# A change to a kernel

A Trainium2 kernel in raw Bass. Each change is traced through the code before it is run; then its result is given, and at the end why.

## The inputs

From the reference program:

~~~python
kernel_name = 'mk_gnn_preln_d1_gnn_r32_4bff94'
_drawn_inputs = setup_inputs
def setup_inputs(seed: int=0):
    np.random.seed(seed)
    _w = jnp.asarray
    def _rec_inputs():
        import jax
        import jax.numpy as jnp
        _gk = jax.random.key(seed)
        x = -1.686e-05 + 1 * jax.random.normal(jax.random.fold_in(_gk, 1), (3125, 160), jnp.float32)
        _s = jax.random.randint(jax.random.fold_in(_gk, 2), (25000,), 0, 3125, jnp.int32)
        _d = jax.random.randint(jax.random.fold_in(_gk, 3), (25000,), 0, 3125, jnp.int32)
        _loop = jnp.arange(3125, dtype=jnp.int32)
        src = jnp.concatenate([_s, _d, _loop])
        dst = jnp.concatenate([_d, _s, _loop])
        _o = jnp.argsort(dst, stable=True)
        src = src[_o]
        dst = dst[_o]
        edge_attr_4 = -0.000107899 + 1.00008 * jax.random.normal(jax.random.fold_in(_gk, 11), (53125, 4), jnp.float32)
        edge_attr_8 = jax.random.uniform(jax.random.fold_in(_gk, 12), (53125, 8), jnp.float32, 0.0, 1)
        return (x, src, dst, edge_attr_4, edge_attr_8)
    x, src, dst, edge_attr_4, edge_attr_8 = _rec_inputs()
    def _L0_gnn_setup():
        import jax, jax.numpy as jnp
        import numpy as np
        N = 50000
        E = 25000
        MUL0 = 64
        MUL1 = 32
        NB = 8
        HID = 64
        WNUM = MUL0 + MUL0 + MUL1 + MUL1
        D_IN = MUL0 + 3 * MUL1
        AVG_DEG = E / N
        key = jax.random.key(seed)
        ks = jax.random.split(key, 16)
        p = lambda i, s: jax.random.normal(ks[i], s, jnp.float32)
        return {'node_features': p(0, (N, D_IN)), 'edge_sh': p(1, (E, 4)), 'edge_embed': jax.random.uniform(ks[2], (E, NB), jnp.float32), 'W1_s': p(3, (MUL0, MUL0)), 'W1_v': p(4, (MUL1, MUL1)), 'fc_w1': p(5, (NB, HID)), 'fc_b1': jnp.zeros((HID,), jnp.float32), 'fc_w2': p(6, (HID, WNUM)) * 0.1, 'fc_b2': jnp.zeros((WNUM,), jnp.float32), 'W2_s': p(7, (96, 96)), 'W2_v': p(8, (96, MUL1)), 'Wsc_s': p(9, (MUL0, 96)), 'Wsc_v': p(10, (MUL1, MUL1)), 'edge_index': jax.random.randint(ks[11], (2, E), 0, N)}
    _L0_gnn_all = _L0_gnn_setup()
    _L0_gnn_in = {k: v for k, v in _L0_gnn_all.items() if k in ('W1_s', 'W1_v', 'fc_w1', 'fc_b1', 'fc_w2', 'fc_b2', 'W2_s', 'W2_v', 'Wsc_s', 'Wsc_v')}
    del _L0_gnn_all
    return {'x': x, 'src': src, 'dst': dst, 'edge_attr_4': edge_attr_4, 'edge_attr_8': edge_attr_8, 'L0_gnn_W1_s': _L0_gnn_in['W1_s'], 'L0_gnn_W1_v': _L0_gnn_in['W1_v'], 'L0_gnn_fc_w1': _L0_gnn_in['fc_w1'], 'L0_gnn_fc_b1': _L0_gnn_in['fc_b1'], 'L0_gnn_fc_w2': _L0_gnn_in['fc_w2'], 'L0_gnn_fc_b2': _L0_gnn_in['fc_b2'], 'L0_gnn_W2_s': _L0_gnn_in['W2_s'], 'L0_gnn_W2_v': _L0_gnn_in['W2_v'], 'L0_gnn_Wsc_s': _L0_gnn_in['Wsc_s'], 'L0_gnn_Wsc_v': _L0_gnn_in['Wsc_v']}
def setup_inputs(seed=0):
    import zlib
    import numpy as np
    out = dict(_drawn_inputs(seed))
    spreads = {'L0_gnn_fc_b1': (0.0, 0.1), 'L0_gnn_fc_b2': (0.0, 0.1)}
    factors = {}
    for name, (base, spread) in spreads.items():
        noise = np.random.default_rng([zlib.crc32(name.encode()), seed]).standard_normal(out[name].shape)
        drawn = base * np.exp(spread * noise) if base else spread * noise
        out[name] = jnp.asarray(drawn.astype(out[name].dtype))
    for name, factor in factors.items():
        out[name] = (out[name] * factor).astype(out[name].dtype)
    return out
~~~

## The kernel

This version passes the check below. Parts that the changes do not touch are left out, as marked.

~~~python
from contextlib import ExitStack
import concourse.bass as bass
from concourse import mybir
F32 = mybir.dt.float32
I32 = mybir.dt.int32
ALU = mybir.AluOpType
ACT = mybir.ActivationFunctionType
AX = mybir.AxisListType
N = 3125
E = 53125
D = 160
S0, V0, NC = 64, 32, 3
VD = V0 * NC
NB, HID, WN = 8, 64, 192
TE = 128
QT = 4
NQ = -(-E // (TE * QT))
NT = NQ * QT
EP = NT * TE
SLOTS = 4
NI = NQ // SLOTS
WIN = 12
AC = 4
NTN = 125
NN = N // NTN
WIDE = 112
G = 5
NG = NN // G
LEAD = 3
# ... lines 30 to 36 stand in the diff
HEAD_RAW = 3
assert NR % RG == 0
NS, ROWS = 6, 32
SLOW_FROM = NI - NS
NA, ACT_ROWS = 3, 18
ACT_FROM = NI - NA
LAST = E - (NT - 1) * TE
FETCHED = [((SLOW_FROM + m) * SLOTS + 1) * QT + QT - 1 for m in range(NS)] + [
    ((ACT_FROM + m) * SLOTS + 2) * QT + QT - 1 for m in range(NA)] + [NT - 1]
assert 0 < LAST <= ROWS and FETCHED[-1] == ((NI - 1) * SLOTS + SLOTS - 1) * QT + QT - 1
assert NI * SLOTS == NQ and NN * NTN == N and NG * G == NN and NI - LEAD == NN - 2
def build(nc, x, src_raw, src_t, src_q, dst_t, dst_q, sh_t, emb_t, w1s, w1v, fc1, fb1, fc2, fb2, w2s, w2v, wscs, wscv, out):
    ctx = ExitStack()
    with ctx:
        def sb(name, shape, dt=F32):
            return ctx.enter_context(nc.sbuf_tensor(name, shape, dt))
        def sem(name):
            return ctx.enter_context(nc.semaphore(name))
        x_flat = sb("x_sb", [NTN, NN * D])
        z_flat = sb("z_sb", [NTN, NN * D])
        hT_flat = sb("hT", [VD, NN * 2 * NTN])
# ... lines 58 to 65 stand in the diff
        emb = sb("emb", [128, SLOTS, 2 * TE])
        fb1_sb = sb("fb1_sb", [2 * HID, 1])
        fc2_sb = sb("fc2_sb", [2 * HID, 2, WN])
        fb2_sb = sb("fb2_sb", [128, WN])
        hid = sb("hid", [128, 2, 2, TE])
        src_sb = sb("src_sb", [128, NT], I32)
        raw_i = sb("raw_i", [128, NR], I32)
# ... lines 73 to 80 stand in the diff
        agg = sb("agg", [128, (N + WIN) * AC])
        ps = ctx.enter_context(nc.psum_tensor("ps", [128, 8, 512], F32))
        ident = sb("ident", [128, 128])
        w_tab = sb("w_tab", [VD, 128])
        eps = sb("eps", [128, 1])
        zero = sb("zero", [128, 1])
        slow = sb("slow", [128, NS + NA + 1, D])
        slow_i = sb("slow_i", [1, len(FETCHED) * TE], I32)
        raw_flat = sb("raw", [128, NR * D])
        raw = raw_flat.rearrange("p (r d) -> p r d", d=D)
# ... lines 91 to 94 left out
        table = nc.dram_tensor("table", [N, D], F32, kind="Internal").ap()
        agg_v = agg[:, 0:N * AC].rearrange("p (n c) -> p n c", c=AC)
        xv = x.rearrange("(t p) d -> p t d", p=NTN)
        tablev = table.rearrange("(t p) d -> p t d", p=NTN)
        def vec(ap):
            return ap.rearrange("p (m c) -> p c m", c=NC)
        tmp = ctx.enter_context(ExitStack())
        def sbt(name, shape, dt=F32):
            return tmp.enter_context(nc.sbuf_tensor(name, shape, dt))
# ... lines 104 to 117 left out
        spread = sbt("spread", [NQ, QT])
        qrow = sbt("qrow", [NQ, 1])
        early = sbt("early", [NQ, QT])
        most = sbt("most", [NQ, 1])
        widest = sbt("widest", [1, 1])
        s_x = [sem(f"s_x{g}") for g in range(NG)]
        s_raw = [sem(f"s_raw{g}") for g in range(NR // RG)]
        s_slow, s_src, s_rstat, s_rmv, s_rstd2, s_rinv = (sem("s_" + n) for n in ("slow", "src", "rstat", "rmv", "rstd2", "rinv"))
        s_idx, s_dq, s_wn, s_wo, s_oz = (sem("s_" + n) for n in ("idx", "dq", "wn", "wo", "oz"))
        s_pz, s_ident, s_iota, s_zero, s_cact, s_clear = (
            sem("s_" + n) for n in ("pz", "ident", "iota", "zero", "cact", "clear"))
        s_stat, s_std, s_rstd, s_z, s_hT, s_hTsb = (sem("s_" + n) for n in ("stat", "std", "rstd", "z", "hT", "hTsb"))
        s_tstat, s_rawi = sem("s_tstat"), sem("s_rawi")
        s_prod, s_sb, s_tabw, s_own, s_scaled, s_dve = (
            sem("s_" + n) for n in ("prod", "sb", "tabw", "own", "scaled", "dve"))
        s_mm, s_minb, s_row, s_base, s_spread, s_ones = (
            sem("s_" + n) for n in ("mm", "minb", "row", "base", "spread", "ones"))
        node_loads = [
            (w_s[0:S0, 0:S0], w1s), (w_s[0:S0, S0:], wscs),
            (w_v_in[:, 0, :], w1v.unsqueeze(1).broadcast_to([V0, NC, V0])),
            (w_v_in[:, 1, :], wscv.unsqueeze(1).broadcast_to([V0, NC, V0])),
        ]
        other_loads = [
# ... lines 141 to 147 stand in the diff
        def hT_ps(t):
            return ps[0:VD, t % 4, 0:2 * NTN].rearrange("p (a n) -> p a n", a=2)
        def prod_ps(t):
            return ps[0:NTN, 4 + (t // 2) % 3, 256 * (t % 2):256 * (t % 2) + S0 + 128]
        minb_ps, most_ps = ps[:, 7, 0:NT], ps[0:1, 3, 0:NQ]
        def pair_ps(k):
            return ps[0:NTN, 4 + k % 3, :].rearrange("p (t d) -> p t d", d=256)[:, :, 0:D]
        def node_sp(sp):
            sp.dma_start(raw_i[:, :], src_raw).then_inc(s_rawi, 16)
            for g in range(NG):
                for lo, hi in ((0, WIDE), (WIDE, NTN)):
                    sp.dma_start(x_sb[lo:hi, g * G:g * G + G, :], xv[lo:hi, g * G:g * G + G, :]).then_inc(s_x[g], 16)
# ... lines 160 to 162 left out
            for m, t in enumerate(FETCHED):
                sp.dma_start(slow_i[:, m * TE:m * TE + TE], src_q[t:t + 1, :]).then_inc(s_slow, 16)
            sp.dma_start(sh_sb[:, :, :], sh_t).then_inc(s_idx, 16)
            sp.wait_ge(s_oz, 1)
            for dst, w in other_loads:
                sp.dma_start(dst, w).then_inc(s_wo, 16)
            for t0, t1, pairs in stores:
                sp.wait_ge(s_sb, pairs)
                for lo, hi in ((0, WIDE), (WIDE, NTN)):
                    sp.dma_start(tablev[lo:hi, t0:t1, :], prod[lo:hi, t0:t1, :]).then_inc(s_tabw, 16)
            sp.wait_ge(s_spread, 1)
        def node_pool(pool):
            nc.gpsimd.memset(ident[:, :], 0.0).then_inc(s_ident, 1)
            pool.wait_ge(s_ident, 1)
            nc.gpsimd.affine_select(out=ident[:, :], in_=ident[:, :], compare_op=ALU.not_equal, fill=1.0, base=0,
                                    pattern=[[-1, 128]], channel_multiplier=1).then_inc(s_ident, 1)
            nc.gpsimd.iota(qrow[:, :], pattern=[[0, 1]], base=0, channel_multiplier=NTN,
# ... lines 180 to 186 stand in the diff
                           allow_small_or_imprecise_dtypes=True).then_inc(s_iota, 1)
            pool.wait_ge(s_rawi, 16)
            for r in range(NR):
                nc.gpsimd.indirect_dma_start(
                    raw[:, r, :], None, x,
                    bass.IndirectOffsetOnAxis(ap=raw_i[:, r:r + 1], axis=0)).then_inc(s_raw[r // RG], 16)
            pool.wait_ge(s_src, 16)
            pool.wait_ge(s_spread, 1)
        def node_act(act):
# ... lines 196 to 199 left out
            nc.scalar.copy(emb[:, :, :], zero[:, 0:1].unsqueeze(2).broadcast_to([128, SLOTS, 2 * TE]))
            act.wait_ge(s_own, 2)
            act.wait_ge(s_wn, 16 * len(node_loads))
            nc.scalar.activation(w_s[0:S0, :], w_s[0:S0, :], ACT.Copy, scale=S0 ** -0.5)
            for comp in range(NC):
                ins = nc.scalar.activation(w_tab[:, V0 * comp:V0 * (comp + 1)], w_v_in[:, 0, :], ACT.Copy,
                                           scale=own_c[:, comp:comp + 1])
            ins.then_inc(s_scaled, 1)
# ... lines 208 to 214 left out
            def clear(lo, hi):
                nc.scalar.copy(agg[:, lo:hi], zero[:, 0:1].broadcast_to([128, hi - lo])).then_inc(s_cact, 1)
# ... lines 217 to 238 left out
        def node_dve(dve):
            chain = [0]
            def link(ins):
                chain[0] += 1
                ins.then_inc(s_dve, 1)
# ... lines 244 to 248 left out
            def mean_and_variance(g):
                dve.wait_ge(s_tstat, g * G + G)
                for t in range(g * G, g * G + G):
                    ins = nc.vector.bn_aggr(meanvar[:, t, :], stats[:, t, :])
                ins.then_inc(s_stat, 1)
            def scale_and_bias(g):
# ... lines 255 to 257 left out
                nc.vector.scalar_tensor_tensor(nmr[:, sl], meanvar[:, sl, 0], -1.0, rstd[:, sl],
                                               ALU.mult, ALU.mult).then_inc(s_rstd, 1)
                dve.wait_ge(s_rstd, g + 1)
            def normalised(g):
                for t in range(g * G, g * G + G):
                    nc.vector.tensor_scalar(z_sb[:, t, :], x_sb[:, t, :], rstd[:, t:t + 1], nmr[:, t:t + 1],
                                            ALU.mult, ALU.add).then_inc(s_z, 1)
            def minima():
                dve.wait_ge(s_dq, 16)
                dve.wait_ge(s_iota, 1)
                nc.vector.tensor_reduce(dmax[:, :], dq[:, :, :], AX.X, ALU.max)
                link(nc.vector.tensor_reduce(dmin[:, :], dq[:, :, :], AX.X, ALU.min))
                link(nc.vector.scalar_tensor_tensor(early[:, :], dmin[:, :], -float(SLOTS),
                                                    qrow[:, :].broadcast_to([NQ, QT]), ALU.mult, ALU.add))
                nc.vector.tensor_tensor(spread[:, :], dmax[:, :], dmin[:, :], ALU.subtract)
                link(nc.vector.tensor_scalar(early[:, :], early[:, :], float(NTN * (SLOTS * (LEAD - 1) - 2)), float(WIN),
                                             ALU.is_gt, ALU.mult))
                link(nc.vector.tensor_tensor(spread[:, :], spread[:, :], early[:, :], ALU.add))
                nc.vector.tensor_tensor(diag[:, :, :], dmin[:, :].unsqueeze(1).broadcast_to([NQ, NQ, QT]),
                                        ident[0:NQ, 0:NQ].unsqueeze(2).broadcast_to([NQ, NQ, QT]), ALU.mult)
                nc.vector.tensor_reduce(most[:, :], spread[:, :], AX.X, ALU.max).then_inc(s_mm, 1)
            def output_weights():
                dve.wait_ge(s_wo, 16 * len(other_loads))
# ... lines 281 to 287 stand in the diff
                for r in range(g * RG, g * RG + RG):
                    nc.vector.bn_stats(raw_stats[:, r, :], raw[:, r, :]).then_inc(s_rstat, 1)
                dve.wait_ge(s_rstat, g * RG + RG)
                for r in range(g * RG, g * RG + RG):
                    ins = nc.vector.bn_aggr(raw_mv[:, r, :], raw_stats[:, r, :])
                ins.then_inc(s_rmv, 1)
            def raw_scale(g):
                sl = slice(g * RG, g * RG + RG)
                dve.wait_ge(s_rstd2, g + 1)
                nc.vector.reciprocal(raw_rstd[:, sl], raw_rstd[:, sl])
                nc.vector.tensor_copy(raw_mean[:, sl], raw_mv[:, sl, 0]).then_inc(s_rinv, 1)
            def windows():
                dve.wait_ge(s_idx, 32)
                dve.wait_ge(s_minb, 1)
                nc.vector.scalar_tensor_tensor(dstrel[:, 0:NT], dst_sb[:, :], float(WIN), minb_ps,
                                               ALU.add, ALU.subtract)
                nc.vector.tensor_scalar_add(base[:, :], minb_ps[0:1, :], -float(WIN)).then_inc(s_base, 1)
            def passes_needed():
                dve.wait_ge(s_row, 1)
                link(nc.vector.tensor_reduce(widest[:, :], most_ps, AX.X, ALU.max))
# ... lines 308 to 313 left out
            nc.vector.memset(ps[64:96, 0, 2 * TE:3 * TE], 0.0).then_inc(s_pz, 1)
# ... lines 315 to 317 left out
            nc.vector.memset(w_tab[:, V0 * NC:], 0.0).then_inc(s_own, 1)
# ... lines 319 to 344 left out
        def node_pe(pe):
# ... lines 346 to 371 left out
            nc.tensor.transpose(most_ps, most[:, :], ident[0:NQ, 0:NQ]).then_inc(s_row, 1)
# ... lines 373 to 377 left out
        gath = sb("gath", [128, SLOTS, QT, D])
        P = sb("P", [128, 2, QT, PC])
        hr = sb("hr", [128, D])
        hrT = sb("hrT", [VD, 2, TE])
        aggT = sb("aggT", [128, AC, NTN])
        hTt = sb("hTt", [VD, 2, NTN])
        gates = [sb(f"gates{k}", [NTN, V0]) for k in range(3)]
        xh = [sb(f"xh{k}", [NTN, D]) for k in range(3)]
        res = [sb(f"res{k}", [NTN, D]) for k in range(3)]
        p_emb = [sem(f"p_emb{h}") for h in range(SLOTS // 2)]
        p_gath = [sem(f"p_gath{u}") for u in range(SLOTS)]
        p_last = [sem(f"p_last{j}") for j in range(QT)]
        p_slow = [sem(f"p_slow{m}") for m in range(len(FETCHED))]
        p_hidps, p_hid, p_w, p_prod, p_S, p_out, p_agg, p_win = (
# ... lines 392 to 401 stand in the diff
        rawT_ps = ps[0:VD, 0, 2 * TE:4 * TE].rearrange("p (a n) -> p a n", a=2)
        raw_ps = ps[:, 0, 2 * TE:2 * TE + D]
        def landed(i, u):
            whole = (i + 1) * (16 * QT)
            if u == 1 and isinstance(i, int) and i >= SLOW_FROM:
                return whole - 16 * (i - SLOW_FROM + 1)
            if u == 2 and isinstance(i, int) and i >= ACT_FROM:
                return whole - 16 * (i - ACT_FROM + 1)
            if u < SLOTS - 1 or isinstance(i, int) and i < RAW_FROM:
# ... lines 411 to 414 left out
        def out_ps(u):
            return ps[:, 6 + u % 2, 0:QT * WIN * AC].rearrange("p (j n c) -> p j n c", j=QT, c=AC)
        def last_ps(j):
            lo = WIN * AC * (j % 2) * (j < 2)
            return ps[:, (2, 2, 3, 7)[j], lo:lo + WIN * AC].rearrange("p (n c) -> p n c", c=AC)
        o_ps = [ps[0:NTN, 7, 2 * TE:2 * TE + WN], ps[0:NTN, 1, 0:WN], ps[0:NTN, 0, 0:WN]]
        def of(t):
            return 0 if not isinstance(t, int) or t < NN - 2 else t - (NN - 3)
# ... lines 423 to 429 left out
        def passes():
            with nc.Block() as block:
                @block.sync
                def _(sp):
                    def embeddings(i, u):
                        q = i * SLOTS + u
                        if i > 0:
                            sp.wait_ge(p_hidps, q - SLOTS + 2)
                        sp.dma_start(emb[0:2 * NB, u:u + 2, :], emb_t[:, q * 2 * TE:(q + 2) * 2 * TE].rearrange(
                            "p (u e) -> p u e", u=2)).then_inc(p_emb[u // 2], 16)
                    def store(t):
                        sp.wait_ge(n_res, t + 1)
                        sp.dma_start(out[bass.ds(t * NTN, NTN), :], res[of(t)][:, :]).then_inc(n_out, 16)
                    def fetch(m, p, r):
                        sp.dma_start(slow[p:p + 1, m, :], table[bass.ds(r, 1), :]).then_inc(p_slow[m], 16)
# ... lines 445 to 474 left out
                def _(pool):
                    pool.wait_ge(s_tabw, TABLE_IN)
                    for q in range(NQ):
                        u = q % SLOTS
                        if q >= SLOTS:
                            pool.wait_ge(p_prod, q - SLOTS + 1)
                            pool.wait_ge(p_w, q - 1)
                        raw_tile = u == SLOTS - 1 and q // SLOTS >= RAW_FROM
                        slow_tile = u == 1 and q // SLOTS >= SLOW_FROM or u == 2 and q // SLOTS >= ACT_FROM
                        for j in range(QT - raw_tile - slow_tile):
                            t = q * QT + j
                            arrived = p_gath[u] if q < NQ - 1 else p_last[j]
                            nc.gpsimd.indirect_dma_start(
                                gath[:, u, j, :], None, table,
                                bass.IndirectOffsetOnAxis(ap=src_sb[:, t:t + 1], axis=0)).then_inc(arrived, 16)
                    for u in range(SLOTS):
                        pool.wait_ge(p_gath[u], landed(NI - 1 - u // (SLOTS - 1), u))
                    for j in range(QT - 1):
                        pool.wait_ge(p_last[j], 16)
                @block.scalar
                def _(act):
                    def node_columns(t, added):
                        act.wait_ge(p_agg, added)
# ... lines 498 to 501 left out
                        nc.scalar.copy(hTt.rearrange("p a n -> p (a n)"),
                                       hT_flat[:, bass.ds(t * (2 * NTN), 2 * NTN)]).then_inc(n_cols, 1)
                    def node_tile(t):
# ... lines 505 to 509 left out
                        nc.scalar.activation(res[k][:, 0:S0], o_ps[k][:, 0:S0], ACT.Silu).then_inc(n_act, 1)
                    def step(i, u, tile=None):
                        q = i * SLOTS + u
                        act.wait_ge(p_hidps, q + 1)
                        if not (isinstance(i, int) and q < 2):
                            act.wait_ge(p_w, q - 1)
                        ins = nc.scalar.activation(hid[:, u % 2, :, :].rearrange("p g e -> p (g e)"), hid_ps(u), ACT.Silu,
                                                   bias=fb1_sb[:, 0:1])
                        if i >= SLOW_FROM and u == 0:
                            act.wait_ge(p_slow[i - SLOW_FROM], 16 * TE)
                            act.wait_ge(p_prod, q - 2)
                            ins = nc.scalar.copy(gath[:, 1, QT - 1, :], slow[:, i - SLOW_FROM, :])
                        if i >= ACT_FROM and u == 1:
                            act.wait_ge(p_slow[NS + i - ACT_FROM], 16 * TE)
                            act.wait_ge(p_prod, q - 2)
                            ins = nc.scalar.copy(gath[:, 2, QT - 1, :], slow[:, NS + i - ACT_FROM, :])
                        if i >= RAW_TO and u == 2:
                            act.wait_ge(p_slow[NS + NA], 16 * LAST)
                            act.wait_ge(p_prod, q - 2)
                            ins = nc.scalar.copy(gath[:, SLOTS - 1, QT - 1, :], slow[:, NS + NA, :])
                        with_raw = RAW_FROM <= i < RAW_TO
                        if with_raw and u == 0:
                            ins = nc.scalar.copy(hrT[:, :, :], rawT_ps)
                        if with_raw and u == 2:
                            act.wait_ge(p_prod, q - 2)
                            ins = nc.scalar.copy(gath[:, SLOTS - 1, QT - 1, :], raw_ps)
                        ins.then_inc(p_hid, 1)
                        if isinstance(i, int) and i == 0 and u < 2:
                            act.wait_ge(p_prime, 2 * u + 2)
                        else:
                            act.wait_ge(p_prod, q - 1)
                        nc.scalar.copy(w_ps(u)[:, :, 0:WN],
                                       fb2_sb[:, :].unsqueeze(1).broadcast_to([128, QT, WN])).then_inc(p_seed, 1)
# ... lines 543 to 548 left out
                    rows = []
                    def fetch_rows(i, u):
# ... lines 551 to 561 left out
                        for n in range(n0 + ACT_ROWS * u // SLOTS, min(n0 + ACT_ROWS * (u + 1) // SLOTS, n1)):
                            m, p = NS + n // TE, n % TE
                            act.dma_start(slow[p:p + 1, m, :], table[bass.ds(rows[n - n0], 1), :]).then_inc(p_slow[m], 16)
                    def raw_std(g):
                        act.wait_ge(p_rmv, g - HEAD_RAW + 1)
                        sl = slice(g * RG, g * RG + RG)
                        nc.scalar.activation(raw_rstd[:, sl], raw_mv[:, sl, 1], ACT.Sqrt,
                                             bias=eps[:, 0:1]).then_inc(p_rstd, 1)
# ... lines 570 to 578 left out
                    node_columns(NN - 2, (NQ - 2) * QT)
                    node_tile(NN - 2)
                    node_tile(NN - 1)
                    act.wait_ge(n_res, NN)
                    act.dma_start(out[N - NTN + WIDE:N, :], res[2][WIDE:NTN, :]).then_inc(n_out, 16)
                @block.vector
                def _(dve):
                    nc.vector.tensor_scalar_add(dstrel[:, 0:NT], dstrel[:, 0:NT], -float(WIN))
                    nc.vector.tensor_scalar(base[:, :], base[:, :], float(WIN), float(N - 1),
                                            ALU.add, ALU.min).then_inc(p_win, 1)
# ... lines 589 to 636 stand in the diff
                            max_val=(N - 1) * AC, skip_runtime_bounds_check_because="base is clamped to [0, N)")[1]
                    def add_windows(q, u, cols, more=True, tile=None):
# ... lines 639 to 645 stand in the diff
                                dve.wait_ge(n_act, tile + 1)
                            if not (isinstance(q, int) and q == 0 and j == 0):
                                dve.wait_ge(p_agg, q * QT + j)
                            a = agg[:, bass.ds(cols[j], WIN * AC)]
                            nc.vector.tensor_tensor(a, out_ps(u)[:, j, :, :].rearrange("p n c -> p (n c)"), a,
                                                    ALU.add).then_inc(p_agg, 1)
                    def last_add(j, col):
                        dve.wait_ge(p_out, NQ + max(j, 1))
                        dve.wait_ge(p_agg, NT - QT + j)
                        a = agg[:, bass.ds(col, WIN * AC)]
                        nc.vector.tensor_tensor(a, last_ps(j).rearrange("p n c -> p (n c)"), a, ALU.add).then_inc(p_agg, 1)
                    def with_input(t):
                        if not (isinstance(t, int) and (t == 0 or of(t))):
                            dve.wait_ge(n_res, t)
                        nc.vector.scalar_tensor_tensor(xh[of(t)][:, :], z_flat[:, bass.ds(t * D, D)], 0.0,
                                                       x_flat[:, bass.ds(t * D, D)], ALU.max, ALU.add).then_inc(
                                                           n_xlast if of(t) else n_xh, 1)
                    def gated(t):
                        dve.wait_ge(n_act, t + 1)
                        g = gates[of(t)][:, :].unsqueeze(1).broadcast_to([NTN, NC, V0])
                        v = o_ps[of(t)][:, 96:192].rearrange("p (c m) -> p c m", c=NC)
                        nc.vector.tensor_tensor(vec(res[of(t)][:, S0:D]), v, g, ALU.mult).then_inc(n_gate, 1)
                    def residual(t):
# ... lines 669 to 674 left out
                        nc.vector.tensor_tensor(r, r, xh[of(t)][:, :], ALU.add).then_inc(n_res, 1)
                    def raw_moments(g):
                        dve.wait_ge(s_raw[g], 16 * RG)
                        for r in range(g * RG, g * RG + RG):
                            nc.vector.bn_stats(raw_stats[:, r, :], raw[:, r, :]).then_inc(p_rstat, 1)
                        dve.wait_ge(p_rstat, (g - HEAD_RAW + 1) * RG)
                        for r in range(g * RG, g * RG + RG):
                            ins = nc.vector.bn_aggr(raw_mv[:, r, :], raw_stats[:, r, :])
                        ins.then_inc(p_rmv, 1)
                    def raw_scale(g):
                        sl = slice(g * RG, g * RG + RG)
                        dve.wait_ge(p_rstd, g - HEAD_RAW + 1)
                        nc.vector.reciprocal(raw_rstd[:, sl], raw_rstd[:, sl])
                        nc.vector.tensor_copy(raw_mean[:, sl], raw_mv[:, sl, 0]).then_inc(p_rinv, 1)
                        dve.wait_ge(p_rinv, g - HEAD_RAW + 1)
                    def raw_rows(i):
                        r = i - RAW_FROM
                        nc.vector.tensor_tensor(hr[:, :], raw_flat[:, bass.ds(r * D, D)],
                                                raw_mean[:, bass.ds(r, 1)].broadcast_to([128, D]),
                                                ALU.subtract).then_inc(p_rsub, 1)
                        dve.wait_ge(p_rsub, r + 1)
                        nc.vector.scalar_tensor_tensor(hr[:, :], hr[:, :], 0.0,
                                                       raw_rstd[:, bass.ds(r, 1)].broadcast_to([128, D]),
                                                       ALU.max, ALU.mult).then_inc(p_rh, 1)
# ... lines 699 to 705 stand in the diff
                            if tile is not None and u == 0:
                                dve.wait_ge(n_cols, tile + 1)
                            if isinstance(i, int) and q == NQ - 1:
                                return last(tile, u, cols)
                            add_windows(q - 2, u, cols, tile=tile if u == 1 else None)
                        products(i, q, u)
                        if tile is not None:
                            if u == 1:
                                gated(tile)
                                with_input(tile)
                        if u == 0 and not (isinstance(i, int) and (i < RAW_FROM - 1 or i + 1 >= RAW_TO)):
                            if not (isinstance(i, int) and i < RAW_FROM):
                                dve.wait_ge(p_hidps, q + 1)
                            raw_rows(i + 1)
                        if tile is not None:
                            if u == 3:
                                residual(tile)
                            if u == 3 and isinstance(i, int) and i == NI - 2:
                                with_input(NN - 2)
                                with_input(NN - 1)
                    def last(tile, u, third):
                        cols, rest = columns(NQ - 2), columns(NQ - 1)
# ... lines 728 to 754 left out
                    dve.wait_ge(p_agg, NT)
                @block.tensor
                def _(pe):
                    def prime(bank):
                        nc.tensor.matmul(ps[:, bank, 0:256 + WN], x_flat[:, 0:128], x_flat[:, 0:256 + WN],
                                         start=True, stop=True).then_inc(p_prime, 1)
                    def hidden(i, q, u):
                        with_raw = not (isinstance(i, int) and (i < RAW_FROM or i >= RAW_TO))
                        if with_raw and u == 0:
                            pe.wait_ge(p_rh, i - RAW_FROM + 1)
                        pe.wait_ge(p_emb[u // 2], (i + 1) * 16)
                        if not (isinstance(q, int) and q < 2):
                            pe.wait_ge(p_hid, q - 1)
                        ins = nc.tensor.matmul(hid_ps(u), fc1_sb[:, :], emb[:, u, :], start=True, stop=True)
                        if with_raw and u == 0:
                            nc.tensor.transpose(rawT_ps[0:S0, 0, :], hr[:, 0:S0], ident[:, :])
                            ins = nc.tensor.transpose(rawT_ps[:, 1, :], hr[:, S0:D], ident[:, :])
                        if with_raw and u == 2:
                            nc.tensor.matmul(raw_ps[:, 0:S0], hrT[0:S0, 0, :], w_s[0:S0, 0:S0], start=True, stop=True)
                            ins = nc.tensor.matmul(raw_ps[:, S0:D], hrT[:, 1, :], w_tab[:, 0:VD], start=True, stop=True)
                        ins.then_inc(p_hidps, 1)
                    def weights(q, u):
                        pe.wait_ge(p_hid, q + 1)
                        pe.wait_ge(p_seed, q + 1)
                        for g in range(2):
                            ins = nc.tensor.matmul(w_ps(u)[:, 2 * g:2 * g + 2, 0:WN], hid[:, u % 2, g, :], fc2_sb[:, :, :],
# ... lines 781 to 793 stand in the diff
                        if not (isinstance(q, int) and q < 2):
                            pe.wait_ge(p_agg, (q - 1) * QT)
                        for j in range(QT):
                            ins = scatter_tile(P[:, u % 2, j, :], S[:, u % 2, j, :, :], out_ps(u)[:, j, :, :])
                        ins.then_inc(p_out, 1)
                    def last_scatter(j):
                        u = SLOTS - 1
                        pe.wait_ge(p_prod, NQ + j)
                        if j == 0:
                            pe.wait_ge(p_S, NQ)
                        if j == 3:
                            pe.wait_ge(p_agg, NT - 2 * QT)
                        scatter_tile(P[:, u % 2, j, :], S[:, u % 2, j, :, :], last_ps(j)).then_inc(p_out, 1)
                    def own_part(o, h0, h1):
                        nc.tensor.matmul(o[:, 0:96], h0, w_s[:, S0:], start=True, stop=False, skip_group_check=True)
# ... lines 809 to 818 stand in the diff
                        if not (isinstance(t, int) and t == 0):
                            pe.wait_ge(n_gate, t)
                        own_part(o_ps[of(t)], hTt[:, 0, :], hTt[:, 1, :])
                        sums_part(o_ps[of(t)], [aggT[:, k, :] for k in range(AC)])
                    def step(i, u, tile=None):
                        q = i * SLOTS + u
                        first = isinstance(i, int) and i == 0
                        if u < SLOTS - 1:
                            hidden(i, q + 1, u + 1)
                        elif not (isinstance(i, int) and i == NI - 1):
# ... lines 829 to 831 left out
                        if not (first and u < 2):
                            if tile is not None and u == 3:
                                pe.wait_ge(n_gate, tile + 1)
                            scatter(q - 2, u)
                        if tile is not None and u == 1:
# ... lines 837 to 858 left out
                    pe.wait_ge(p_agg, NT)
                    sums_part(o_ps[2], [agg_v[:, N - NTN:N, k] for k in range(AC)])
            nums = [s.num for s in pass_sems]
# ... lines 862 to 865 left out
        with nc.Fori(0, end, WIN):
            passes()
def kernel(**inputs):
# ... lines 869 to 874 left out
    dst = np.pad(a["dst"], (0, pad), mode="edge")
    sh = np.pad(a["edge_attr_4"], ((0, pad + QT * TE), (0, 0)))
    emb = np.pad(a["edge_attr_8"], ((0, pad), (0, 0))).reshape(NQ, 2, 2, TE, NB).transpose(2, 4, 0, 1, 3)
    emb = emb.reshape(2 * NB, NQ * 2 * TE)
    p = "L0_gnn_"
    arrays = {
        "x": a["x"],
        "src_raw": src.reshape(NT, TE).T[:, (RAW_FROM + 1) * SLOTS * QT - 1:RAW_TO * SLOTS * QT:SLOTS * QT],
        "src_t": src.reshape(NT, TE).T,
# ... lines 884 to 890 stand in the diff
        "fc2": a[p + "fc_w2"], "fb2": a[p + "fc_b2"][None, :],
        "w2s": a[p + "W2_s"], "w2v": a[p + "W2_v"],
        "wscs": a[p + "Wsc_s"], "wscv": a[p + "Wsc_v"],
    }
    arrays = {k: np.ascontiguousarray(v) for k, v in arrays.items()}
    nc = bacc.Bacc("TRN2", target_bir_lowering=False, num_devices=1)
    aps = [nc.dram_tensor(k, v.shape, mybir.dt.from_np(v.dtype), kind="ExternalInput").ap() for k, v in arrays.items()]
    o = nc.dram_tensor("out", (N, D), F32, kind="ExternalOutput").ap()
# ... lines 899 to 901 left out
~~~

## The check

Each version is built for the chip and then run in the instruction-level simulator with its race detector on. The run must end, and the outputs must be finite and agree with the reference within bounds. A version can fail by a data race, a semaphore race, a deadlock, NaN or inf, wrong values, a read of memory that it has not written, or a refusal by the build. The simulator fills memory that was never written with NaN and refuses most reads of bytes that still belong to an earlier tile.

## Change 1, to the kernel above

~~~diff
--- before.py
+++ after.py
@@ -30,7 +30,8 @@
 EPS = 1e-5
 DVE_CLEAR = 5120
 WARM_NODES = 17
-PC = 320
+PC = 256
+MATCH = 4
 RAW_FROM, RAW_TO = 1, NI - 1
 NR = RAW_TO - RAW_FROM
 RG = 6
@@ -58,8 +59,10 @@
         x_sb = x_flat.rearrange("p (t d) -> p t d", d=D)
         z_sb = z_flat.rearrange("p (t d) -> p t d", d=D)
         hT = hT_flat.rearrange("p (t a n) -> p t a n", a=2, n=NTN)
-        wo_v = sb("wo_v", [VD, V0])
-        wo_s = sb("wo_s", [128, 96])
+        wo_0 = sb("wo_0", [128, 96 + 2 * V0])
+        wo_sv = sb("wo_sv", [128, V0])
+        wo_vs2 = sb("wo_vs2", [V0, V0])
+        wo_vv = sb("wo_vv", [2 * V0, 96])
         w_s = sb("w_s", [VD, S0 + 96])
         w_own = sb("w_own", [VD, NC, V0])
         fc1_sb = sb("fc1_sb", [128, 2 * HID])
@@ -73,8 +76,8 @@
         dstrel = sb("dstrel", [128, NT + QT])
         sh_sb = sb("sh_sb", [128, NT + QT, 4])
         iota = sb("iota", [128, WIN])
-        M = sb("M", [128, QT, WIN])
-        S = sb("S", [128, 2, QT, WIN, 4])
+        S = sb("S", [128, 2, QT, WIN, MATCH + 1])
+        turned = sb("turned", [128, QT, VD])
         base = sb("base", [1, NT])
         base_i = sb("base_i", [1, NT], I32)
         widest_i = sb("widest_i", [1, 1], I32)
@@ -141,7 +144,9 @@
             (fc1_sb[0:NB, 0:HID], fc1), (fc1_sb[NB:2 * NB, HID:], fc1),
             (fb1_sb[0:HID, :], fb1), (fb1_sb[HID:, :], fb1), (fc2_sb[0:HID, 0, :], fc2), (fc2_sb[HID:, 1, :], fc2),
             (fb2_sb[:, :], fb2.broadcast_to([128, WN])),
-            (wo_v[:, :], w2v), (wo_s[0:S0, :], w2s[0:S0, :]), (wo_s[96:128, :], w2s[S0:96, :]),
+            (wo_0[0:S0, 0:96], w2s[0:S0, :]), (wo_0[S0:96, 96:96 + V0], w2v[S0:96, :]),
+            (wo_0[96:128, 96 + V0:], w2v[S0:96, :]), (wo_sv[S0:128, :], w2v[0:S0, :]),
+            (wo_vs2[:, :], w2v[S0:96, :]), (wo_vv[V0:2 * V0, :], w2s[S0:96, :]),
         ]
         stores = [(0, 6, 3), (6, 12, 6), (12, 18, 9), (18, 22, 11), (22, NN, 13)]
         TABLE_IN = 32 * len(stores)
@@ -180,7 +185,7 @@
                            allow_small_or_imprecise_dtypes=True).then_inc(s_iota, 1)
             nc.gpsimd.memset(fc1_sb[:, :], 0.0)
             nc.gpsimd.memset(fc2_sb[:, :, :], 0.0)
-            nc.gpsimd.memset(wo_s[:, :], 0.0).then_inc(s_oz, 1)
+            nc.gpsimd.memset(wo_0[:, :], 0.0).then_inc(s_oz, 1)
             nc.gpsimd.memset(dstrel[:, NT:], 0.0)
             nc.gpsimd.memset(slow[:, NS + NA, :], 0.0)
             nc.gpsimd.iota(iota[:, :], pattern=[[1, WIN]], base=0, channel_multiplier=0,
@@ -281,7 +286,7 @@
                 dve.wait_ge(s_wn, 16 * len(node_loads))
                 nc.vector.tensor_tensor(w_own[:, :, :], w_v_in[:, 1, :].unsqueeze(1).broadcast_to([VD, NC, V0]),
                                         own_c[:, :].unsqueeze(2).broadcast_to([VD, NC, V0]), ALU.mult)
-                for ap, k in ((wo_v[:, :], c), (wo_s[0:96, :], c), (wo_s[96:128, :], c * 3.0 ** -0.5)):
+                for ap, k in ((wo_0[:, :], c), (wo_sv[S0:128, :], c), (wo_vs2[:, :], c), (wo_vv[V0:2 * V0, :], c * 3.0 ** -0.5)):
                     nc.vector.tensor_scalar_mul(ap, ap, k)
             def raw_moments(g):
                 dve.wait_ge(s_raw[g], 16 * RG)
@@ -392,10 +397,10 @@
             sem("p_" + n) for n in ("hidps", "hid", "w", "prod", "S", "out", "agg", "win"))
         p_rstat, p_rmv, p_rstd, p_rinv, p_rsub, p_rh = (
             sem("p_" + n) for n in ("rstat", "rmv", "rstd", "rinv", "rsub", "rh"))
-        p_prime, p_seed, p_M = (sem("p_" + n) for n in ("prime", "seed", "M"))
+        p_prime, p_seed, p_M, p_turn, p_dot = (sem("p_" + n) for n in ("prime", "seed", "M", "turn", "dot"))
         n_cols, n_ps, n_act, n_xh, n_xlast, n_gate, n_res, n_out = (
             sem("n_" + n) for n in ("cols", "ps", "act", "xh", "xlast", "gate", "res", "out"))
-        pass_sems = p_emb + p_gath + p_last + p_slow + [p_rstat, p_rmv, p_rstd, p_rinv, p_rsub, p_rh, p_prime, p_seed, p_M, p_hidps, p_hid, p_w, p_prod, p_S, p_out, p_agg, p_win,
+        pass_sems = p_emb + p_gath + p_last + p_slow + [p_rstat, p_rmv, p_rstd, p_rinv, p_rsub, p_rh, p_prime, p_seed, p_M, p_turn, p_dot, p_hidps, p_hid, p_w, p_prod, p_S, p_out, p_agg, p_win,
                                       n_cols, n_ps, n_act, n_xh, n_xlast, n_gate, n_res, n_out]
         def hid_ps(u):
             return ps[:, u % 2, 0:2 * TE]
@@ -589,48 +594,67 @@
                     dve.wait_ge(p_win, 1)
                     nc.vector.tensor_scalar_mul(base_i[:, :], base[:, :], float(AC)).then_inc(p_win, 1)
                     dve.wait_ge(p_win, 2)
-                    def matches(q):
+                    def matches(q, u):
                         t = q * QT
-                        if not (isinstance(q, int) and q == 0):
-                            dve.wait_ge(p_S, q)
-                        nc.vector.tensor_tensor(M[:, :, :], iota[:, :].unsqueeze(1).broadcast_to([128, QT, WIN]),
+                        if not (isinstance(q, int) and q < 2):
+                            dve.wait_ge(p_out, q - 1)
+                        nc.vector.tensor_tensor(S[:, u % 2, :, :, MATCH], iota[:, :].unsqueeze(1).broadcast_to([128, QT, WIN]),
                                                 dstrel[:, bass.ds(t, QT)].unsqueeze(2).broadcast_to([128, QT, WIN]),
                                                 ALU.is_equal).then_inc(p_M, 1)
                     def selectors(q, u):
                         dve.wait_ge(p_M, q + 1)
                         nc.vector.tensor_tensor(
-                            S[:, u % 2, :, :, :], M[:, :, :].unsqueeze(3).broadcast_to([128, QT, WIN, 4]),
+                            S[:, u % 2, :, :, 0:MATCH],
+                            S[:, u % 2, :, :, MATCH].unsqueeze(3).broadcast_to([128, QT, WIN, 4]),
                             sh_sb[:, bass.ds(q * QT, QT), :].unsqueeze(2).broadcast_to([128, QT, WIN, 4]),
                             ALU.mult).then_inc(p_S, 1)
                     def products(i, q, u):
                         dve.wait_ge(p_gath[u], landed(i, u))
                         dve.wait_ge(p_w, q + 1)
                         w, g, pu = w_ps(u), gath[:, u, :, :], P[:, u % 2, :, :]
-                        nc.vector.tensor_tensor(pu[:, :, 0:128].rearrange("p j (a m) -> p j a m", a=2),
+                        nc.vector.tensor_tensor(turned.rearrange("p j (c m) -> p j c m", c=NC),
+                                                g[:, :, S0:D].rearrange("p j (c m) -> p j c m", c=NC),
+                                                sh_sb[:, bass.ds(q * QT, QT), 0:NC].unsqueeze(3).broadcast_to(
+                                                    [128, QT, NC, V0]), ALU.mult).then_inc(p_turn, 1)
+                        nc.vector.tensor_tensor(pu.rearrange("p j (a m) -> p j a m", m=S0)[:, :, 0:4:3, :],
                                                 w[:, :, 0:128].rearrange("p j (a m) -> p j a m", a=2),
                                                 g[:, :, 0:S0].unsqueeze(2).broadcast_to([128, QT, 2, S0]), ALU.mult)
-                        for a in range(2):
-                            lo = 128 + V0 * a
-                            ins = nc.vector.tensor_tensor(
-                                pu[:, :, 128:PC].rearrange("p j (c a m) -> p j c a m", c=NC, a=2)[:, :, :, a, :],
-                                w[:, :, lo:lo + V0].unsqueeze(2).broadcast_to([128, QT, NC, V0]),
-                                g[:, :, S0:D].rearrange("p j (c m) -> p j c m", c=NC), ALU.mult)
-                        ins.then_inc(p_prod, 1)
+                        dve.wait_ge(p_turn, q + 1)
+                        nc.vector.tensor_reduce(pu[:, :, 160:192], turned.rearrange("p j (c m) -> p j m c", c=NC),
+                                                AX.X, ALU.add).then_inc(p_dot, 1)
+                        nc.vector.tensor_tensor(
+                            pu[:, :, 64:160].rearrange("p j (c m) -> p j c m", c=NC),
+                            w[:, :, 128:160].unsqueeze(2).broadcast_to([128, QT, NC, V0]),
+                            g[:, :, S0:D].rearrange("p j (c m) -> p j c m", c=NC), ALU.mult)
+                        dve.wait_ge(p_dot, q + 1)
+                        nc.vector.tensor_tensor(pu[:, :, 160:192], w[:, :, 160:192], pu[:, :, 160:192],
+                                                ALU.mult).then_inc(p_prod, 1)
                     def last_products(j):
+                        k = j
                         u = SLOTS - 1
                         if j < QT - 1:
                             dve.wait_ge(p_last[j], 16)
                         dve.wait_ge(p_w, NQ)
                         w, g, pj = w_ps(u)[:, j, :], gath[:, u, j, :], P[:, u % 2, j, :]
+                        t = (NQ - 1) * QT + j
+                        nc.vector.tensor_tensor(turned[:, j, :].rearrange("p (c m) -> p c m", c=NC),
+                                                g[:, S0:D].rearrange("p (c m) -> p c m", c=NC),
+                                                sh_sb[:, t, 0:NC].unsqueeze(2).broadcast_to([128, NC, V0]),
+                                                ALU.mult).then_inc(p_turn, 1)
                         nc.vector.tensor_tensor(
-                            pj[:, 0:128].rearrange("p (a m) -> p a m", a=2),
+                            pj.rearrange("p (a m) -> p a m", m=S0)[:, 0:4:3, :],
                             w[:, 0:128].rearrange("p (a m) -> p a m", a=2),
                             g[:, 0:S0].unsqueeze(1).broadcast_to([128, 2, S0]), ALU.mult)
+                        dve.wait_ge(p_turn, NQ + k)
+                        nc.vector.tensor_reduce(pj[:, 160:192], turned[:, j, :].rearrange("p (c m) -> p m c", c=NC),
+                                                AX.X, ALU.add).then_inc(p_dot, 1)
                         nc.vector.tensor_tensor(
-                            pj[:, 128:PC].rearrange("p (c a m) -> p c a m", c=NC, a=2),
-                            w[:, 128:WN].rearrange("p (a m) -> p a m", a=2).unsqueeze(1).broadcast_to([128, NC, 2, V0]),
-                            g[:, S0:D].rearrange("p (c m) -> p c m", c=NC).unsqueeze(2).broadcast_to([128, NC, 2, V0]),
-                            ALU.mult).then_inc(p_prod, 1)
+                            pj[:, 64:160].rearrange("p (c m) -> p c m", c=NC),
+                            w[:, 128:160].unsqueeze(1).broadcast_to([128, NC, V0]),
+                            g[:, S0:D].rearrange("p (c m) -> p c m", c=NC), ALU.mult)
+                        dve.wait_ge(p_dot, NQ + k)
+                        nc.vector.tensor_tensor(pj[:, 160:192], w[:, 160:192], pj[:, 160:192],
+                                                ALU.mult).then_inc(p_prod, 1)
                     def columns(q):
                         return nc.values_load_multi_w_load_instructions(
                             base_i[0:1, bass.ds(q * QT, QT)], engines=[mybir.EngineType.DVE], min_val=0,
@@ -639,7 +663,7 @@
                         dve.wait_ge(p_out, q + 1)
                         for j in range(QT):
                             if more and j == 0:
-                                matches(q + 2)
+                                matches(q + 2, u)
                             if more and j == 1:
                                 selectors(q + 2, u)
                             if tile is not None and j == 0:
@@ -699,7 +723,7 @@
                     def step(i, u, tile=None):
                         q = i * SLOTS + u
                         if isinstance(i, int) and q < 2:
-                            matches(q)
+                            matches(q, u)
                             selectors(q, u)
                         else:
                             cols = columns(q - 2)
@@ -781,13 +805,9 @@
                                                    start=False, stop=True, skip_group_check=True)
                         ins.then_inc(p_w, 1)
                     def scatter_tile(pj, sj, oj):
-                        nc.tensor.matmul(oj[0:64, :, 0:3], pj[:, 64:128], sj[:, :, 1:4], start=True, stop=True)
-                        nc.tensor.matmul(oj[0:64, :, 3], pj[:, 0:64], sj[:, :, 0], start=True, stop=True)
-                        for c in range(NC):
-                            lo = 128 + 64 * c
-                            ins = nc.tensor.matmul(oj[64:128, :, c:4:3 - c], pj[:, lo:lo + 64], sj[:, :, 0:2 + c:1 + c],
-                                                   start=(c == 0), stop=(c == NC - 1), skip_group_check=True)
-                        return ins
+                        nc.tensor.matmul(oj[:, :, 0], pj[:, 0:128], sj[:, :, 3], start=True, stop=True)
+                        nc.tensor.matmul(oj[0:64, :, 1:4], pj[:, 128:192], sj[:, :, 2:5], start=True, stop=True)
+                        return nc.tensor.matmul(oj[64:128, :, 1:4], pj[:, 192:256], sj[:, :, 0:3], start=True, stop=True)
                     def scatter(q, u):
                         pe.wait_ge(p_prod, q + 1)
                         pe.wait_ge(p_S, q + 1)
@@ -809,10 +829,12 @@
                         nc.tensor.matmul(o[:, 96:192], h1, w_own.rearrange("p c k -> p (c k)"),
                                          start=False, stop=False, skip_group_check=True)
                     def sums_part(o, sums):
-                        nc.tensor.matmul(o[:, 0:96], sums[3], wo_s[:, :], start=False, stop=False, skip_group_check=True)
-                        for k in range(NC):
-                            ins = nc.tensor.matmul(o[:, 96 + V0 * k:96 + V0 * (k + 1)], sums[k][0:VD, :], wo_v[:, :],
-                                                   start=False, stop=(k == NC - 1), skip_group_check=True)
+                        for rows, k, lo, weight in (
+                                (slice(0, 128), 0, 0, wo_0), (slice(V0, 2 * V0), 3, 0, wo_vv), (slice(S0, 128), 1, 96, wo_sv),
+                                (slice(S0, 128), 2, 96 + V0, wo_sv), (slice(S0, 128), 3, 96 + 2 * V0, wo_sv),
+                                (slice(0, V0), 2, 96 + 2 * V0, wo_vs2)):
+                            ins = nc.tensor.matmul(o[:, lo:lo + weight.shape[1]], sums[k][rows, :], weight[rows, :],
+                                                   start=False, stop=(weight is wo_vs2), skip_group_check=True)
                         ins.then_inc(n_ps, 1)
                     def node_tile(t):
                         pe.wait_ge(n_cols, t + 1)
@@ -884,7 +906,7 @@
         "src_q": src.reshape(NT, TE),
         "dst_t": dst.reshape(NT, TE).T,
         "dst_q": dst.reshape(NQ, QT, TE),
-        "sh_t": sh.reshape(NT + QT, TE, 4).transpose(1, 0, 2),
+        "sh_t": sh.reshape(NT + QT, TE, 4).transpose(1, 0, 2)[:, :, [1, 2, 3, 0]],
         "emb_t": emb,
         "w1s": a[p + "W1_s"], "w1v": a[p + "W1_v"],
         "fc1": a[p + "fc_w1"], "fb1": a[p + "fc_b1"][:, None],
~~~

### Trace

1. Hunks in order.
 - `PC` goes from 320 to 256 and `MATCH = 4` is new.
 - `wo_v`, `wo_s` become `wo_0`, `wo_sv`, `wo_vs2`, `wo_vv`.
 - `M` goes, `S` gets 5 columns, `turned` is new.
 - `other_loads` gets six output-weight DMAs in place of three, on `s_wo`.
 - The Pool memset on `s_oz` moves to `wo_0`.
 - `output_weights` scales the four new tensors.
 - `p_turn`, `p_dot` join `pass_sems`.
 - `matches`, `selectors`, `products`, `last_products` are rewritten and the callers of `matches` pass `u`.
 - `scatter_tile` has three matmuls and `sums_part` six.
 - `sh_t` columns are permuted to [1, 2, 3, 0].

2. Sizes. NQ = 104, NT = 416, NI = 26, NR = 24. Persistent bytes per partition change by -128 - 384 - 192 + 384 + 1536 + 640 + 128 + 128 + 384 = +2496. `P` shrinks by 2048 in the pass phase, so growth there is 448. The printed sizes (agg 50192, hT 25000, x and z 32000, raw 15360, slow 6400 and others) come to roughly 190 KB, well under the 208 KiB usable. Two semaphores are added and sit in the same order in the creation list and in `pass_sems`.

3. New weights: who writes them? `wo_0` is cleared whole, and SP waits `s_oz` before its three loads: rows 0:64 cols 0:96, rows 64:96 cols 96:128, rows 96:128 cols 128:160. `wo_sv[64:128]`, `wo_vs2[0:32]`, `wo_vv[32:64]` are loaded over exactly the rows that `sums_part` reads. The DVE waits `16 * len(other_loads)`, which grows with the list, then scales those same rows. The factor is c everywhere except `wo_vv`, which takes c/sqrt(3) as the old rows 96:128 did. All starts are at 0, 32, 64 or 96.

4. `matches(q, u)` writes `S[:, u % 2, :, :, MATCH]`. Can PE still be reading that slot? For q = 0 and 1 the slots are fresh in the pass. For q = 2, `add_windows(0, 2)` has waited `p_out >= 1`, and `matches` waits `p_out >= 1`, which is scatter(0). For q = 50 both wait 49, scatter(48) complete, same parity. For q = 103 the value is 102. In the dynamic loop q = 4i + u keeps u % 2 == q % 2.

5. The removed wait `p_S >= q` guarded `M`, a single buffer. Is its duty met for the match column? The reader of the old value is selectors(q-2). scatter(q-2) waits `p_S >= q - 1`, and its `p_out` increment is what `matches(q)` waits on, so the read is finished. `selectors` then waits `p_M >= q + 1`, so its `p_S` also covers the column that PE now reads directly. Its output columns 0:4 do not touch column 4.

6. `products`, q = 0: `turned` is written, `p_turn` = 1, waited as q + 1 before the reduce. The reduce writes `pu[:, :, 160:192]`, `p_dot` = 1, waited before the in-place multiply. For q = 1 the write to `turned` follows the `p_dot >= 1` wait, so the old reduce is done. At q = 102 both counts reach 103. Overwriting `P` needs scatter(q-2), covered by `p_out >= q - 1` in `add_windows`. The final multiply carries `p_prod`, and the 64:160 product before it is on the same in-order engine; the Trainium skill describes ScalarE/VectorE queues as strict FIFO with a pipeline flush after each DVE op.

7. `last_products(j)`: counts before it are NQ - 1 = 103, so j = 0 makes 104 = NQ + 0 and j = 3 makes 107. Does the call order matter? `last_scatter` waits `p_prod >= NQ + j`, which fits ascending j; the calls themselves are left out. `turned[:, j, :]` is a fresh row per j, and the j = 3 gather row still comes under `p_w >= NQ`.

8. Shapes: `[:, :, 0:4:3, :]` of four 64-wide groups gives groups 0 and 3, that is 0:64 and 192:256. `tensor_reduce` takes [128, 4, 32, 3] to [128, 4, 32]. Every operand has at most three free dimensions. `w` is the only PSUM input of each op, and both SBUF inputs start at partition 0.

9. Arithmetic of the scatter. `sj` now holds sh1, sh2, sh3, sh0, match. Column 0 takes P[0:128] with sh0: rows 0:64 the scalar message, 64:96 vector component 0, 96:128 component 1. Rows 0:64 of columns 1:4 take P[128:192] with (sh3, sh0, match): column 2 rows 0:32 is component 2 times sh0, column 3 rows 32:64 is the dot message. Rows 64:128 take P[192:256] with (sh1, sh2, sh3). The remaining row groups are finite leftovers.

10. Does `sums_part` pick exactly those? `wo_0` over column 0 fills outputs 0:96, 96:128 and 128:160. `wo_vv` with column 3 rows 32:64 adds to 0:96. `wo_sv` with columns 1, 2, 3 adds to 96, 128, 160. `wo_vs2` with column 2 rows 0:32 adds to 160:192. The leftovers are never selected: column 1 rows 0:64, column 2 rows 32:64, column 3 rows 0:32. All terms of the old sum are present once.

11. Padding: the raw match is not zero for padded edges. Their sh is 0, so `turned` and the dot product are 0, and the added value is 0. Row validity is as before, since `slow` slot NS + NA is cleared.

12. PSUM flags. Each scatter matmul has start=True and no later accumulation depends on it, so clearing bits over the bank is harmless; all 128 rows × 4 columns are written. In `sums_part`, `own_part` has already written 0:192, so start=False adds throughout.

13. Row tiles: `wo_vv` uses rows 32:64 and `wo_sv` rows 64:128, both into one bank back to back. The skill's PSUM page warns that TensorE writes from different row tiles of one tiling mode into one bank × quadrant can collide, while its TensorE page says matmuls start and complete in program order. These two tiles differ in size (32 and 64 rows), a case the Trainium skill does not say. No printed wait separates them, so some risk remains.

14. `sums` rows above 96 for k < 3 are newly read from `aggT`. The copy that fills `aggT` is left out; the old k = 3 read needed all 128 rows. `agg` itself receives 128 rows from every add.

15. Weighing: no count, slot or layout is out of step. The riskiest new access is the write of the match column into the double-buffered `S`, closed by `dve.wait_ge(p_out, q - 1)`. The remaining doubts are the row-tiled accumulation and the unseen `aggT` copy. The forecast is a pass.

Verdict before the run: it passes the check (chance of passing: 83 in 100).

### Result

The version failed with a data race.

~~~text
PsumBankConflict: PSUM bank conflict (core 0): PE WRITE(ps) and the earlier PE WRITE(ps) both use PSUM bank 7, partitions 0-31, and nothing orders them: the earlier instruction is PE instruction #324 and engine PE is only synchronized with PE instructions through #291. PSUM collision: two Tensor Engine matmuls from different row tiles (stationary operands at SBUF partitions 32 and 0, tiling mode 32x128) write the same PSUM bank quadrant (partitions 0-124 and 0-124) without ordering. The PE array runs different row tiles of one tiling mode concurrently; on trn2 this is NRT error 1004 (PSUM_COLLISION) at 4 or more fp32 columns per matmul and silently wrong sums at 1-2 columns.
Prior Instruction I-13897 :  PE Matmult out=[dt.float32@ps_set+3840:[[4096, 125], [1, 96]]] in=[dt.float32@wo_vv_set+3072:[[96, 32], [1, 96]], dt.float32@aggT_set+16375:[[500, 32], [1, 125]]] start_tensor_calc=False stop_tensor_calc=False tile_size=(32, 128) tile_position=(32, 0) 
Current Instruction I-13901 :  PE Matmult out=[dt.float32@ps_set+4000:[[4096, 125], [1, 32]]] in=[dt.float32@wo_vs2_set:[[32, 32], [1, 32]], dt.float32@aggT_set+250:[[500, 32], [1, 125]]] start_tensor_calc=False stop_tensor_calc=True tile_size=(32, 128) tile_position=(0, 0)  update:S[n_ps]++1
~~~

## Trying a fix

The earlier instruction, #324, is the `wo_vv` matmul: 32 stationary rows at partition 32, out at ps+3840, which is bank 7, column 256, or `o_ps[0]` column 0. The current one is `wo_vs2`: 32 rows at partition 0, out at ps+4000, `o_ps[0]` column 160. Their columns are disjoint, but bank and quadrants are shared. Both run in mode 32x128, on different row tiles. PE is synchronized only through #291; queue order is not enough. The change's `sums_part` introduced both tiles. Step 13 doubted `wo_vv` against `wo_sv`, whose modes differ, and missed this pair. The repair must remove or order that same-mode pair. Padding `wo_vs2` with zero rows to 128 needs no new semaphore; padding either to 64 would meet `wo_sv` in its mode.

~~~diff
--- before.py
+++ after.py
@@ -62,5 +62,5 @@
         wo_0 = sb("wo_0", [128, 96 + 2 * V0])
         wo_sv = sb("wo_sv", [128, V0])
-        wo_vs2 = sb("wo_vs2", [V0, V0])
+        wo_vs2 = sb("wo_vs2", [128, V0])
         wo_vv = sb("wo_vv", [2 * V0, 96])
         w_s = sb("w_s", [VD, S0 + 96])
@@ -147,5 +147,5 @@
             (wo_0[0:S0, 0:96], w2s[0:S0, :]), (wo_0[S0:96, 96:96 + V0], w2v[S0:96, :]),
             (wo_0[96:128, 96 + V0:], w2v[S0:96, :]), (wo_sv[S0:128, :], w2v[0:S0, :]),
-            (wo_vs2[:, :], w2v[S0:96, :]), (wo_vv[V0:2 * V0, :], w2s[S0:96, :]),
+            (wo_vs2[0:V0, :], w2v[S0:96, :]), (wo_vv[V0:2 * V0, :], w2s[S0:96, :]),
         ]
         stores = [(0, 6, 3), (6, 12, 6), (12, 18, 9), (18, 22, 11), (22, NN, 13)]
@@ -186,4 +186,5 @@
             nc.gpsimd.memset(fc1_sb[:, :], 0.0)
             nc.gpsimd.memset(fc2_sb[:, :, :], 0.0)
+            nc.gpsimd.memset(wo_vs2[:, :], 0.0)
             nc.gpsimd.memset(wo_0[:, :], 0.0).then_inc(s_oz, 1)
             nc.gpsimd.memset(dstrel[:, NT:], 0.0)
@@ -833,5 +834,5 @@
                                 (slice(0, 128), 0, 0, wo_0), (slice(V0, 2 * V0), 3, 0, wo_vv), (slice(S0, 128), 1, 96, wo_sv),
                                 (slice(S0, 128), 2, 96 + V0, wo_sv), (slice(S0, 128), 3, 96 + 2 * V0, wo_sv),
-                                (slice(0, V0), 2, 96 + 2 * V0, wo_vs2)):
+                                (slice(0, 128), 2, 96 + 2 * V0, wo_vs2)):
                             ins = nc.tensor.matmul(o[:, lo:lo + weight.shape[1]], sums[k][rows, :], weight[rows, :],
                                                    start=False, stop=(weight is wo_vs2), skip_group_check=True)
~~~

`wo_vs2` becomes a full-height tile, leaving `wo_vv` the only 32-row tile of `sums_part`; `wo_sv` always starts at 64. The memset precedes the one carrying `s_oz`, so the load follows the clearing, and no count changes. The tensor still takes 128 bytes per partition. Zero rows now multiply all of column 2, whose leftovers are finite if the unseen `aggT` copy fills them, which is likely. A later hidden fault remains possible. Chance of passing: 85 in 100.

The patched version passed the check.

The run confirms the cure in the simulator; the patched version was not run on a chip. No 32-row pair remains, and six matmuls stay; given up is only the short contraction of `wo_vs2`, and one Pool memset is added. The forecast's "Zero rows now multiply all of column 2" is false: only rows 32:128 meet zeros, rows 0:32 meet weights. Its condition on the `aggT` copy guessed at left-out lines.

## Why change 1 failed

The rule stands in the message and in the Trainium skill's PSUM page: different row tiles of one tiling mode may not write one bank × quadrant at once, and software must order them. Before the change `sums_part` had no such pair: the old `wo_s` and `wo_v` matmuls, over 128 and 96 rows, both started at row 0.

Row tiles of one mode that nothing orders can fault on a chip: the skill measured error 1004 at 4 or more columns, and these have 96 and 32. Three `wo_sv` matmuls of another mode stand between the two, and this exact sequence was not run on a chip.

The trace in hindsight. Step 13 went wrong. It opened the right question but tested only "`wo_vv` uses rows 32:64 and `wo_sv` rows 64:128", and stayed with that pair, whose tiles "differ in size (32 and 64 rows)". It never reached `(slice(0, V0), 2, 96 + 2 * V0, wo_vs2)`, four matmuls after `wo_vv`. Step 10 had already named rows 0:32 for `wo_vs2`, so listing start and height of all six entries would have shown it. Step 13 also set program-order completion beside the collision rule as if it weakened it; the PSUM page requires synchronization between row tiles regardless, and having found that "No printed wait separates them", the step should have gone on to every pair. Step 15 then ranked the match column of `S` as the riskiest access, although its wait closes it. The byte sums of step 2 (+2496, and +448 in the pass phase) and the count walks of steps 4 to 7 hold. The patched version keeps the `wo_vv` and `wo_sv` tiles of step 13's pair and passes.

To carry over. When a matmul is split so that it contracts over part of the partitions, list each piece's start row, tile size and output bank, and compare all pairs, not only neighbours: different row tiles of one tiling mode into one bank × quadrant need an ordering, even for disjoint columns.
